# A change to a kernel

A Trainium2 kernel in raw Bass. Each change is traced through the code before it is run; then its result is given, and at the end why.

## The inputs

From the reference program:

~~~python
kernel_name = 'mk_conv_attn_hybrid_d4_conv_nhwc768_r4_7e69f8'
~~~

The reference program's inputs, by name, type and shape:

~~~text
x: float32 [8, 16, 16, 192]
L0_conv_qkv_w: float32 [192, 576]
L0_conv_qkv_b: float32 [576]
L0_conv_proj_w: float32 [192, 192]
L0_conv_proj_b: float32 [192]
L0_conv_rel_pos_h: float32 [27, 16]
L0_conv_rel_pos_w: float32 [27, 16]
L0_conv_norm1_w: float32 [192]
L0_conv_norm1_b: float32 [192]
L0_conv_norm2_w: float32 [192]
L0_conv_norm2_b: float32 [192]
L0_conv_fc1_w: float32 [192, 768]
L0_conv_fc1_b: float32 [768]
L0_conv_fc2_w: float32 [768, 192]
L0_conv_fc2_b: float32 [192]
L1_conv_w_qkv: float32 [192, 576]
L1_conv_b_qkv: float32 [576]
L1_conv_w_proj: float32 [192, 192]
L1_conv_b_proj: float32 [192]
L1_conv_rel_pos_h: float32 [63, 16]
L1_conv_rel_pos_w: float32 [63, 16]
L2_attn_W_kqv: float32 [192, 576]
L2_attn_b_kqv: float32 [576]
L2_attn_W_proj: float32 [192, 192]
L2_attn_b_proj: float32 [192]
L2_ffn_router_w: float32 [8, 192]
L2_ffn_w1: float32 [8, 512, 192]
L2_ffn_w2: float32 [8, 192, 512]
L3_attn_w_qkv: float32 [192, 576]
L3_attn_w_out: float32 [192, 192]
L3_attn_b_out: float32 [192]
L3_ffn_w_router: float32 [4, 192]
L3_ffn_gamma1: float32 [192]
L3_ffn_beta1: float32 [192]
L3_ffn_w1: float32 [1344, 192]
L3_ffn_b1: float32 [1344]
L3_ffn_w2: float32 [384, 960]
L3_ffn_b2: float32 [384]
~~~

## The kernel

This version passes the check below. Parts that the changes do not touch are left out, as marked.

~~~python
from contextlib import ExitStack
import numpy as np
import concourse.bass as bass
from concourse import mybir
F32 = mybir.dt.float32
BF16 = mybir.dt.bfloat16
ALU = mybir.AluOpType
ACT = mybir.ActivationFunctionType
AX = mybir.AxisListType
B, HH, WW, D = 8, 16, 16, 192
NTOK = HH * WW
HEADS, HD = 12, 16
QUADS, QH = 3, 4
IMGS = 2
TURNS = B // IMGS
T = IMGS * NTOK
TT = T // 128
CH = 96
WS = 14
# ... lines 20 to 29 left out
PLACES = B * NTOK // 128
ALL = TURNS * TT
LATE = ALL - TT
FIRST = (2 * LATE * 128 - E2 * 127) // 128
REST = TILES - FIRST
SAFE = FIRST + 2 * TT + E2 - 1
# ... lines 36 to 40 left out
VW = 2 * HD
WL = 2 * QUADS * 128 + D
WD = 4 * 128 + D
class Attn:
    def __init__(self, name, scale, rel=0, pad=False, causal=False, merge=False):
        self.name, self.scale, self.rel, self.pad, self.causal = name, scale, rel, pad, causal
        self.dense = not rel
        self.rows_of = (0, 0, 1) if self.dense else (0, 1, 2)
        self.mark = (HD, 0, HD) if self.dense else (HD, HD, HD)
        self.noted = (0, 2, 0) if self.dense else (0, 1, 0)
        self.values_at = 4 * 128 if self.dense else 6 * 128
        kinds = ("pads", "full") if pad else ("full",)
        self.units = [(kind, 2 * s + k) for s in range(QUADS) for kind in kinds for k in range(2)]
        self.per = 2 * len(kinds)
# ... lines 55 to 66 left out
        self.maxima = [late + units[:1] for late, units in zip(held, firsts)]
        self.front = {u: 2 * i for units in firsts for i, u in enumerate(units)}
        self.back = {u: 2 - 2 * i for units in seconds for i, u in enumerate(units)}
        self.last = {b: max([u for u, c in self.front.items() if c == b], default=-1) for b in (0, 2)}
L0 = Attn("l0", HD ** -0.5, rel=WS, pad=True, merge=True)
L1 = Attn("l1", HD ** -0.5, rel=HH, merge=True)
L2 = Attn("l2", HD ** -0.5, causal=True, merge=True)
L3 = Attn("l3", D ** -0.5)
L4 = Attn("l4", HD ** -0.5)
LAYERS = L0, L1, L2, L3
PAIRS = 6
# ... lines 78 to 84 stand in the diff
WITH_B1_NEXT = "nSncSncTSncnWnScWTScSVTcSncSVScnVcnWcc"
WITH_B1_HIDDEN = "nScnhSchTSchWhScWTScSVTcSncWSVScnVcnWcc"
WITH_B2_HIDDEN = "SchShTShcWhScTScSVTScSVScV"
WITH_B2_NEXT = "ScnSnTSncWnScTScSVTScSVScV"
FIRST_HOPS = 6
ROWS_A = 8
TILE_ORDER = "ccPcMcMcMcMcMcM" + "rM" * 7 + "M" * (TILES - 15) + "nnMM"
class Signals:
    def __init__(self, nc, ctx, loop, names, per):
        self.sem = {n: ctx.enter_context(nc.semaphore(f"{loop}_{n}")) for n in names}
        self.per = {n: per.get(n, 1) for n in names}
        self.made = dict.fromkeys(names, 0)
class Port:
    def __init__(self, signals):
        self.s = signals
        self.seen = dict.fromkeys(signals.sem, 0)
        self.base = dict(self.seen)
        self.stage(0, 0)
        self.starting = True
    def stage(self, turn, coming=None, rounds=0, looping=False):
        self.turn, self.coming, self.rounds, self.looping = turn, coming, rounds, looping
        self.starting = False
        self.seen["dve_step"] = 0
    def next(self, name, n=1):
        self.seen[name] += n
        return self.s.sem[name], self.rounds * self.s.per[name] + self.seen[name]
    def passed(self, name, n):
        self.seen[name] += n
    def mark(self):
        self.base = dict(self.seen)
    def behind(self, name, n):
        return self.base[name] + n > self.seen[name]
    def to(self, name, n):
        return self.next(name, self.base[name] + n - self.seen[name])
    def ended(self, names, n):
        for name in names:
            self.seen[name] = self.base[name] + n
    def adds(self, name):
        self.s.made[name] += self.looping
        return self.s.sem[name], 1
    def own(self, name):
        self.seen[name] += 1
        return self.s.sem[name], self.seen[name]
# ... lines 128 to 140 stand in the diff
    at = dict.fromkeys("STVW", 0)
    for piece in plan:
        if piece in at:
            attend(piece, at[piece])
            at[piece] += 1
        elif sides[piece] is not None:
            next(sides[piece], None)
def start_a(q, run, jobs):
    first, a1, a2, a3 = jobs
    for _ in first(q, 0):
        pass
    run(q, L0, 0, START_A, n=first(q, 1))
def round_a(q, run, jobs, more):
# ... lines 154 to 161 stand in the diff
def start_b(q, run, jobs, ahead=None):
    first, hidden, b1, b2 = jobs
    started = ahead or [first(q, im) for im in range(IMGS)]
    for _ in started[0]:
        pass
    for _ in range(FIRST_HOPS):
        next(started[1], None)
    run(q, L3, 0, PLAIN, n=started[1])
def tiles(plan, begin, tile, **sides):
    k = 0
    for piece in plan:
        if piece == "P":
            begin()
        elif piece == "M":
            tile(k)
            k += 1
        elif sides[piece] is not None:
            next(sides[piece], None)
    assert k == TILES
def round_b(q, run, jobs, more):
    first, hidden, b1, b2 = jobs
    ahead = [first(q, im) if more else None for im in range(IMGS)]
    run(q, L3, 1, WITH_B1_NEXT, c=b1(q, 0), n=ahead[0])
    run(q, L4, 0, WITH_B1_HIDDEN, c=b1(q, 1), n=ahead[1], h=hidden(q, 0))
    run(q, L4, 1, WITH_B2_HIDDEN, c=b2(q, 0), h=hidden(q, 1))
    if more:
        run(q, L3, 0, WITH_B2_NEXT, c=b2(q, 1), n=ahead[1])
# ... lines 189 to 197 left out
    for hs, ws, at in parts:
# ... lines 199 to 206 left out
def program(nc, a, out, per):
    with ExitStack() as ctx:
        def sb(name, *shape, dt=F32):
            return ctx.enter_context(nc.sbuf_tensor(name, list(shape), dt))
        def sem(name):
            return ctx.enter_context(nc.semaphore(name))
        xall = sb("xall", 128, TURNS * TT, D)
        x = sb("x", 128, TT, D + 1)
        xn = sb("xn", 128, TT, D + 1)
        ou = sb("ou", 128, QUADS, NTOK)
        att = sb("att", 128, 2, D + 1)
        xt = sb("xt", CH + 1, 2, T)
        xp = sb("xp", CH + 1, 2, NTOK)
        qn = sb("qn", 128, QUADS, NTOK)
        qt = sb("qt", 128, IMGS, QUADS, NTOK)
        kz = sb("kz", 128, IMGS, QUADS, NTOK)
        qm = sb("qm", 128, QUADS, NTOK)
        relt = sb("relt", 128, IMGS, QUADS, NTOK)
        v = sb("v", 128, IMGS, 2, HEADS, VW)
# ... lines 226 to 232 stand in the diff
        halves = sb("halves", 128, 4)
        turned_row = sb("turned_row", 128, 4, dt=mybir.dt.int32)
        pall = sb("pall", 128, TURNS * TT, E2)
        stats = sb("stats", 128, TT, 6)
        mv = sb("mv", 128, TT, 2)
        ve = sb("ve", 128, 4)
# ... lines 239 to 243 left out
        gl = sb("gl", 128, TT, E2)
        ge = sb("ge", 128, TT, E2)
        gm = sb("gm", 128, TT)
        gs = sb("gs", 128, TT)
# ... lines 248 to 264 left out
        kpad = zone[:, z0:z0 + 3 * NPAD].rearrange("p (s k) -> p s k", s=QUADS)
# ... lines 266 to 277 left out
        seen, lens, own0, ends, room, base, hop, own, at, early = (small[:, 32 * n:32 * n + 32] for n in range(10))
# ... lines 279 to 281 left out
        lx = zone[:, z0:z0 + 772].rearrange("p (i d) -> p i d", i=TT)
        xg = zone[:, z0 + 772:z0 + 1544].rearrange("p (i d) -> p i d", i=TT)
        yb = zone[:, z0 + 1544:z0 + 2312].rearrange("p (i d) -> p i d", i=TT)
        lw = sb("lw", 128, max(3 * 2 * WL, E2 * 4 * D))
        wp = sb("wp", CH + 1, len(LAYERS), 2, D)
        late = sb("late", 128, 4 * WL)
        lw2 = late[0:CH + 1, 0:4 * WD].rearrange("p (l c n) -> p l c n", l=2, c=2)
        xl = late[:, 0:ALL * (D + 1)].rearrange("p (i d) -> p i d", i=ALL)
        q3, k3 = (lw[:, i * 1536:(i + 1) * 1536].rearrange("p (i s t) -> p i s t", i=IMGS, s=QUADS) for i in range(2))
        v3 = lw[:, 3072:4608].rearrange("p (i k h d) -> p i k h d", i=IMGS, k=2, h=HEADS)
        bufs = {n: (qt, kz, v) for n in ("l0", "l1", "l2")} | {"l3": (q3, k3, v3), "l4": (qt, kz, v)}
        moms = sb("moms", 128, 2, TT, 6)
        mvs = sb("mvs", 128, 2, TT, 2)
        ves = sb("ves", 128, 2, TT)
        rstds2 = sb("rstds2", 128, 2, TT)
# ... lines 297 to 308 left out
        gy = rw[:, 4608:4608 + 4 * TT * D].rearrange("p (b k i d) -> p b k i d", b=2, k=2, i=TT)
        picks = sb("picks", 128, 2, ALL, E2)
        both = sb("both", 128, ALL, E2)
# ... lines 312 to 329 left out
        ident = sb("ident", 128, 128)
# ... lines 331 to 336 left out
        ps = ctx.enter_context(nc.psum_tensor("ps", [128, 8, 512], F32))
# ... lines 338 to 341 left out
        stored = sem("stored")
        sa = Signals(nc, ctx, "a", NAMES, per.get("a", {}))
# ... lines 344 to 352 left out
        placed_rows = nc.dram_tensor("rows_by_expert", ((PLACES * E2 + E2 - 1) * 128, D), F32, kind="Internal").ap()
        sbb = Signals(nc, ctx, "b", NAMES_B, per.get("b", {}))
# ... lines 355 to 359 left out
        loads_qkv = even([(ident[:, :], a["ident"]), (cols[:, :, :], a["cols"]), (one16[:, :], a["one16"]), (keyed[:, :], a["keyed"]), (halves[:, :], a["halves"]), (wts["l0"], a["lw0"])])
# ... lines 361 to 369 left out
        def turn_x(t):
            return xall[:, bass.ds(t * TT, TT), :]
        def image_x(t, im):
            return xall[:, bass.ds(t * TT + im * 2, 2), :]
        block = ctx.enter_context(nc.Block())
        @block.sync
        def _(sp):
            tokens = a["x"].rearrange("(t p) d -> p t d", p=128)
            sp.dma_start(xall[:, 0:TT, :], tokens[:, 0:TT, :]).then_inc(ld_x, 16)
            for dst, src in loads_qkv:
                sp.dma_start(dst, src).then_inc(ld_qkv, 16)
            for dst, src in loads_rel:
                sp.dma_start(dst, src).then_inc(ld_rel, 16)
            for dst, src in loads_rest:
                sp.dma_start(dst, src).then_inc(ld_rest, 16)
            sp.dma_start(xall[:, TT:, :], tokens[:, TT:, :]).then_inc(ld_x_rest, 16)
            sp.wait_ge(blank, 1)
            for e in range(E2):
                rows = placed_rows[e * PLACES * 128:(e + 1) * PLACES * 128, :]
# ... lines 389 to 398 stand in the diff
                if k >= 4:
                    sp.wait_ge(turned, k - 3)
                place = sp.value_load(table[0:1, 0, k:k + 1], min_val=0, max_val=(PLACES * E2 + E2 - 2) * 128)
                sp.dma_start(xin[k % 4], placed_rows[bass.ds(place, 128), :]).then_inc(tile_in[k % 4], 16)
                if k >= 4:
                    sp.wait_ge(up_mm, k - 3)
                row = sp.value_load(table[0:1, 2, k:k + 1], min_val=0, max_val=CH * (E2 - 1))
                sp.dma_start(moe1[:, k % 4, :, :], a["moe1"][bass.ds(row, CH), :, :]).then_inc(w_in[k % 4], 16)
            for k in range(FIRST):
                fetch(k)
            sp.wait_ge(tabled, 2)
            sp.wait_ge(scattered, 16 * 2 * ALL)
            for k in range(FIRST, TILES):
                fetch(k)
                if k == FIRST + 4:
                    for dst, src in loads_b:
                        sp.dma_start(dst, src).then_inc(ld_b, 16)
            sp.wait_ge(down_mm, TILES)
# ... lines 417 to 426 stand in the diff
            def mm(o, w, m, start=True, stop=True):
                return pe.matmul(o, w, m, start=start, stop=stop)
            def fill(o):
                mm(o.rearrange("p (f k) -> p f k", f=2), ident[:, :], ident[:, :].unsqueeze(1).to_broadcast([128, 2, 128]))
            def paired(q, l, im):
                qb, kb, vb = bufs[l.name]
                n = len(l.units)
                valued = []
                def first_scores(u, at):
                    kind, i = l.units[u]
                    b = l.front[u]
                    s = i // 2
                    for j in range(2):
                        r0 = 32 * (2 * (i % 2) + j)
                        r, rr = slice(r0, r0 + 32), slice(r0, r0 + 32)
                        if kind == "pads":
                            o = ps[:, b + j, 0:NPAD]
                            if at == 0:
                                last = mm(o, qb[r, im, s, 128:NTOK], kpad[r, s, :], True, False)
# ... lines 446 to 448 left out
                        half = at // 2 if l.rel else at
                        hs = slice(half * 128, half * 128 + 128)
                        o = ps[:, b + j, half * NTOK:(half + 1) * NTOK]
                        if l.causal:
                            last = pe.matmul(ps[:, b + j, half * 128:half * 256 + 128], qb[r, im, l.rows_of[s], hs],
                                             kb[r, im, s, 0:128 + 128 * half], start=False, stop=True,
                                             skip_group_check=True)
                        elif l.rel and at % 2:
                            last = mm(o, relt[rr, im, s, hs], es[l.name][rr, :], False, True)
                        else:
                            last = mm(o, qb[r, im, l.rows_of[s], hs], kb[r, im, s, :], True, not l.rel)
                    return last
                def second_scores(u, at):
                    kind, i = l.units[u]
                    b = l.back[u]
                    s = i // 2
                    for j in range(2):
                        r0 = 32 * (2 * (i % 2) + j)
                        r, rr = slice(r0, r0 + 32), slice(r0, r0 + 32)
                        half = at // 2 if l.rel else at
                        if kind == "pads":
                            ks = slice(half * BLOCK, (half + 1) * BLOCK)
                            o = ps[0:BLOCK, b + j, half * EDGE:(half + 1) * EDGE]
                            if at % 2 == 0:
                                last = mm(o, kpad[r, s, ks], qm[r, s, INNER:], True, False)
# ... lines 474 to 476 left out
                        hs = slice(half * 128, half * 128 + 128)
                        o = ps[:, b + j, half * NTOK:(half + 1) * NTOK]
                        if l.causal:
                            last = pe.matmul(ps[:, b + j, half * NTOK:NTOK + half * 128], kb[r, im, s, hs],
                                             qm[r, s, half * 128:NTOK], start=False, stop=True, skip_group_check=True)
                        elif l.rel and at % 2:
                            last = mm(o, es[l.name][rr, hs], relt[rr, im, s, :], False, True)
                        else:
                            last = mm(o, kb[r, im, s, hs], qm[r, s, :], True, not l.rel)
# ... lines 486 to 491 left out
                def scores(k):
                    fronts, backs = l.tokens[k]
                    for u in fronts:
                        same = [x for x in range(u) if l.front[x] == l.front[u]]
                        if same and q.behind("max_done", same[-1] + 1):
                            pe.wait_ge(*q.to("max_done", same[-1] + 1))
                    for u in backs:
                        s = u // l.per + 1
                        if q.behind("shift_done", s):
                            pe.wait_ge(*q.to("shift_done", s))
                        top = l.last[l.back[u]] + 1
                        if q.behind("max_done", top):
                            pe.wait_ge(*q.to("max_done", top))
                        same = [x for x in range(u) if l.back[x] == l.back[u]]
                        if same and q.behind("exp_done", same[-1] + 1):
                            pe.wait_ge(*q.to("exp_done", same[-1] + 1))
# ... lines 508 to 515 left out
                    for at in range(max(parts1 + parts2)):
                        for u, parts in zip(fronts, parts1):
                            if at < parts:
                                last = first_scores(u, at)
                                if at == parts - 1:
                                    last.then_inc(*q.adds("sc_mm"))
                        for u, parts in zip(backs, parts2):
                            if at < parts:
# ... lines 524 to 535 stand in the diff
                    bank, t0 = (4, s * NTOK) if s < 2 else (5, NTOK)
                    for k in range(2):
                        c0 = 128 * k if l.causal else 0
                        for j in range(QH):
                            last = mm(ps[32 * j:32 * j + 32, bank, t0 + c0:t0 + NTOK], vb[:, im, k, s * QH + j, :],
                                      pk[:, (2 * s + j // 2) % 4, j % 2, k, 0:NTOK - c0], k == 0, k == 1)
                        if l.pad and k == 0:
                            for block in range(2):
                                for j in range(QH):
                                    mm(ps[32 * j:32 * j + 32, bank, t0 + INNER:t0 + NTOK], vpad[:, s * QH + j, :],
                                       pkp[:, (2 * s + j // 2) % 4, j % 2, block, :], False, False)
                    last.then_inc(*q.adds("pv_mm"))
                def warm():
                    if len(valued) < 2:
                        fill(ps[:, 4, NTOK:T])
                    elif len(valued) == 2:
                        fill(ps[:, 5, NTOK:T])
                    else:
                        fill(ps[:, 2, 0:NTOK])
                def piece(kind, k):
                    if kind == "S":
                        if k == 0:
                            if l.rel:
                                pe.wait_ge(*q.next("strips_ready"))
                            if l.pad:
                                pe.wait_ge(*q.next("packed"))
# ... lines 562 to 572 stand in the diff
                            q.ended(("max_done", "exp_done"), n)
                            q.ended(("shift_done",), QUADS)
                return piece
            def run(q, l, im, plan, **sides):
                play(plan, paired(q, l, im), **sides)
            def flip(q, z, im):
                for c in range(2):
                    for i in range(2):
                        last = pe.transpose(ps[0:CH + 1, 6 + c, i * 128:(i + 1) * 128],
                                            z[:, 2 * im + i, c * CH:c * CH + CH + 1], ident[:, :])
# ... lines 583 to 594 left out
            def qkv_a(q, l, im):
# ... lines 596 to 623 left out
                for half in range(2):
                    pe.wait_ge(*q.next("k12_ready" if half else "q2k0_ready"))
                    fill(ps[:, 7 - half, 0:NTOK])
                    o = ps[:, 7 - half, 0:QUADS * 128].rearrange("p (s h w) -> p s h w", s=QUADS, h=8)
                    for k in range(8):
                        at = 8 * half + k
                        for j in range(QH):
# ... lines 631 to 638 left out
            def first_a(q, im):
                yield
                yield
                if q.starting and not im:
                    pe.wait_ge(ld_qkv, 16 * len(loads_qkv))
                    for _ in range(3):
                        fill(ps[:, 4, NTOK:T])
# ... lines 646 to 649 left out
                for c in range(2):
                    for i in range(2):
                        last = pe.transpose(ps[0:CH + 1, 6 + c, i * 128:(i + 1) * 128],
                                            xn[:, rows_in + i, c * CH:c * CH + CH + 1], ident[:, :])
                last.then_inc(*q.adds("n_turned"))
                yield
                if q.starting and not im:
                    for _ in range(4):
                        fill(ps[:, 4, NTOK:T])
                pe.wait_ge(*q.next("n_xt0"))
                pe.wait_ge(*q.next("n_xt1"))
                yield from qkv_a(q, L0, im)
# ... lines 662 to 699 left out
            def chain_a1(q, im):
                yield from back(q, im, "after qkv")
                yield from project(q, L0, im)
# ... lines 703 to 763 left out
            def first_b(q, im):
# ... lines 765 to 783 left out
                quad_b(L3, xp, 1, q_bank, NTOK).then_inc(*q.adds("n_q_mm"))
# ... lines 785 to 791 left out
                quad_b(L3, xp, 3, k_bank, NTOK).then_inc(*q.adds("n_k_mm"))
                yield
                if not im:
                    pe.wait_ge(*q.next("n_q_ready"))
                    pe.wait_ge(*q.next("n_k_ready"))
                    yield
                value_rows(L3, xp, v_bank).then_inc(*q.adds("n_v_mm"))
                yield
                if im:
                    pe.wait_ge(*q.next("n_k_ready"))
                pe.wait_ge(*q.next("n_v_ready"))
# ... lines 803 to 816 left out
            def back(q, im, free):
# ... lines 818 to 821 left out
                pe.wait_ge(*q.next("at_ready"))
# ... lines 823 to 826 left out
                last.then_inc(*q.adds("back_mm"))
# ... lines 828 to 832 left out
            def chain_b1(q, im):
# ... lines 834 to 864 left out
                quad_b(L4, xi, 1, 6, NTOK).then_inc(*q.adds("q_mm"))
                quad_b(L4, xi, 2, 7, 0)
                quad_b(L4, xi, 3, 7, NTOK).then_inc(*q.adds("k_mm"))
                yield
                pe.wait_ge(*q.next("q_ready"))
                value_rows(L4, xi, 6).then_inc(*q.adds("v_mm"))
# ... lines 871 to 960 left out
        def _(act):
            def paired(q, l):
                n = len(l.units)
                def exponents(b):
                    kind, i = l.units[b]
                    c = l.back[b]
                    if q.behind("st_mm", b + 1):
                        act.wait_ge(*q.to("st_mm", b + 1))
                    if i >= 4:
                        if q.behind("pv_mm", (i - 4) // 2 + 1):
                            act.wait_ge(*q.to("pv_mm", (i - 4) // 2 + 1))
# ... lines 972 to 980 left out
                    act.activation(dst, src, ACT.Exp).then_inc(*q.adds("exp_done"))
                def piece(kind, k):
# ... lines 983 to 987 left out
                    elif kind == "V" and k == QUADS - 1:
                        act.wait_ge(*q.to("pv_mm", QUADS))
# ... lines 990 to 994 left out
                        ins.then_inc(*q.adds("at_ready"))
# ... lines 996 to 998 left out
            def run(q, l, im, plan, **sides):
                play(plan, paired(q, l), **sides)
# ... lines 1001 to 1019 left out
            def qkv_a(q, l, im):
                if l.dense:
# ... lines 1022 to 1026 left out
                    keep_values(v[:, im, :, :, 0:HD], ps[:, 6, 0:2 * D]).then_inc(*q.adds("v_ready"))
# ... lines 1028 to 1041 left out
                keep_values(v[:, im, :, :, 0:HD], ps[:, 7, 0:2 * D]).then_inc(*q.adds("v_ready"))
# ... lines 1043 to 1103 left out
            def first_b(q, im):
# ... lines 1105 to 1118 left out
                dense_keys(L3, k3[:, im], ps[:, k_bank, :]).then_inc(*q.adds("n_k_ready"))
# ... lines 1120 to 1123 left out
                keep_values(v3[:, im, :, :, 0:HD], ps[:, v_bank, 0:2 * D]).then_inc(*q.adds("n_v_ready"))
# ... lines 1125 to 1133 left out
            def chain_b1(q, im):
# ... lines 1135 to 1146 left out
                dense_keys(L4, kz[:, im], ps[:, 7, :]).then_inc(*q.adds("k_ready"))
                yield
                act.wait_ge(*q.next("v_mm"))
                keep_values(v[:, im, :, :, 0:HD], ps[:, 6, 0:2 * D]).then_inc(*q.adds("v_ready"))
# ... lines 1151 to 1167 left out
            def keep(k):
# ... lines 1169 to 1172 left out
                act.dma_start(placed_rows[bass.ds(place, 128), :], yst[:, k % 4, :]).then_inc(tile_out[k % 4], 16)
# ... lines 1174 to 1196 left out
        def _(pool):
# ... lines 1198 to 1203 left out
            def gather(turn, images=range(IMGS)):
                if turn >= 2:
                    pool.wait_ge(combined, IMGS * (turn - 1))
                    pool.wait_ge(sbb.sem["choice_mm"], 2 * IMGS * (turn - 1))
# ... lines 1208 to 1230 left out
            def add_bias(q, im):
                dst = x[:, 2 * im:2 * im + 2, 0:D]
                pool.wait_ge(sa.sem["rows_ready"], ROWS_A * q.turn + 2 * im + 1)
# ... lines 1234 to 1248 left out
            def round_a(q, more):
                for im in range(IMGS):
# ... lines 1251 to 1255 left out
                    if not more and im == 0:
                        pool.wait_ge(sa.sem["pv_mm"], QUADS * (6 * (TURNS - 1) + 2))
# ... lines 1258 to 1271 left out
            pool.memset(late[:, :], 0.0).then_inc(blank, 1)
            pool.wait_ge(set_up, 1)
            q = Port(sa)
# ... lines 1275 to 1277 left out
            for t in range(TURNS - 1):
                q.stage(t, t + 1)
                round_a(q, True)
            q.stage(TURNS - 1)
# ... lines 1282 to 1285 left out
            q = Port(sbb)
# ... lines 1287 to 1293 left out
            for t in range(TURNS - 1):
# ... lines 1295 to 1298 left out
                if t + 2 < TURNS:
                    gather(t + 2)
            q.stage(TURNS - 1)
# ... lines 1302 to 1304 left out
        def _(dve):
# ... lines 1306 to 1333 left out
            def divide(q):
                dve.wait_ge(*q.next("back_mm"))
                z = ps[:, 6:8, 0:QUADS * 128].rearrange("p i (h d) -> p i h d", h=HEADS)
                dve.reciprocal(rsum[:, :, :], z[:, :, :, HD]).then_inc(*q.adds("dve_step"))
                dve.wait_ge(*q.own("dve_step"))
                dve.tensor_tensor(att[:, :, 0:D].rearrange("p i (h d) -> p i h d", h=HEADS), z[:, :, :, 0:HD],
                                  rsum[:, :, :].unsqueeze(3).to_broadcast([128, 2, HEADS, HD]),
                                  ALU.mult).then_inc(*q.adds("div_done"))
            def position_sums(q, l, im):
                if l.pad and q.starting and im == 0:
                    dve.wait_ge(ld_rel, 16 * len(loads_rel))
                    dve.tensor_copy(tri16[:, :], tri[:, :])
                    dve.tensor_copy(ident16[:, :], ident[:, :])
                    dve.tensor_scalar(kpad, kpad, L0.scale, one16[:, 0:1], ALU.mult, ALU.add).then_inc(const_ready, 1)
# ... lines 1348 to 1352 left out
                for half in range(2):
                    dve.wait_ge(*q.next("rel_mm"))
                    if half:
                        dve.wait_ge(*q.next("half_kept"))
                    bank = ps[:, 7 - half, 0:QUADS * 128]
                    z = bank.rearrange("p (s h w) -> p s h w", s=QUADS, h=8)
                    turned_z = bank.rearrange("p (s w h) -> p s h w", s=QUADS, h=HH)
                    lines = slice(8 * half, 8 * half + 8)
                    if l.pad:
                        n = 8 - 2 * half
                        upto = slice(8 * half, 8 * half + n)
# ... lines 1364 to 1368 left out
                        if half:
# ... lines 1370 to 1372 left out
                        if half:
# ... lines 1374 to 1379 left out
                    ins.then_inc(*q.adds("strips_ready" if half else "half_kept"))
                    yield
            def qkv_a(q, l, im):
# ... lines 1383 to 1394 left out
                dve.tensor_scalar(kz[:, im, 0, :], ps[:, 7, NTOK:T], l.scale, one16[:, 0:1], ALU.mult, ALU.add)
# ... lines 1396 to 1401 left out
            def paired(q, l, im):
                qb = bufs[l.name][0]
                n = len(l.units)
                def row_max(u):
                    if q.behind("sc_mm", u + 1):
                        dve.wait_ge(*q.to("sc_mm", u + 1))
                    kind, i = l.units[u]
                    s, j0, b = i // 2, 2 * (i % 2), l.front[u]
                    if kind == "pads":
# ... lines 1411 to 1417 stand in the diff
                    else:
                        ins = dve.tensor_reduce(at, ps[:, b:b + 2, :].rearrange("p j (f k) -> p j f k", f=2), AX.X, ALU.max,
                                                negate=True)
# ... lines 1421 to 1433 stand in the diff
                        if k == 0:
                            q.mark()
                        for u in l.maxima[k]:
                            row_max(u)
# ... lines 1438 to 1445 stand in the diff
            def residual(q, name, bank, im):
                dve.wait_ge(*q.next(name))
                dst = x[:, 2 * im:2 * im + 2, 0:D]
                return dve.tensor_tensor(dst, ps[:, bank, 0:2 * D].rearrange("p (i d) -> p i d", i=2), dst, ALU.add)
            def first_residual(q, im):
                dve.wait_ge(*q.next("proj_mm"))
# ... lines 1452 to 1485 left out
            def by_row(dst, z, which):
                rows = turned_row[:, which:which + 1].unsqueeze(2).unsqueeze(3)
                return dve.copy_predicated(dst, rows.to_broadcast(list(dst.shape)), z)
# ... lines 1489 to 1491 left out
            def normalise(q, part, im, src, dst, to=None):
                dve.wait_ge(*q.next(("rstd_ready", "n_rstd")[part]))
                to = im if to is None else to
                for i in range(2):
                    k = 2 * im + i
                    ins = dve.tensor_scalar(dst[:, 2 * to + i, 0:D], src[:, k, 0:D], mvs[:, part, k, 0:1],
                                            rstds2[:, part, k:k + 1], ALU.subtract, ALU.mult)
                return ins
            def first_a(q, im):
                dve.sem_inc(*q.adds("waited"))
                moments(q, 1, im, turn_x(q.coming), 1e-5)
                yield
                dve.sem_inc(*q.adds("waited"))
                normalise(q, 1, im, turn_x(q.coming), xn, 1 - im).then_inc(*q.adds("n_rows"))
# ... lines 1506 to 1510 left out
                ins.then_inc(*q.adds("n_xt1"))
                yield
                yield from qkv_a(q, L0, im)
            def chain_a1(q, im):
# ... lines 1515 to 1526 left out
                choosing = choose(0, LATE, 1) if q.turn == TURNS - 1 and im == 0 else iter(())
# ... lines 1528 to 1556 left out
                routed = q.turn == TURNS - 1 and im == 0
# ... lines 1558 to 1571 left out
                yield from qkv_a(q, L1, im)
# ... lines 1573 to 1581 left out
            def kept(q):
                if q.turn == 0:
                    dve.wait_ge(zeroed, 16 * (E2 + 1))
                return xl[:, q.turn * TT:(q.turn + 1) * TT, :]
# ... lines 1586 to 1637 left out
            def first_table():
# ... lines 1639 to 1648 left out
                some, mark = flags[:, 0:FIRST, 0:E2], marks[:, 0:FIRST, 0:E2]
# ... lines 1650 to 1697 left out
            def chain_a2(q, im):
# ... lines 1699 to 1706 left out
                if q.turn == TURNS - 1:
                    next(first_listed, None)
                yield
                if q.turn == TURNS - 1:
# ... lines 1711 to 1713 left out
                yield from qkv_a(q, L2, im)
            def chain_a3(q, im):
# ... lines 1716 to 1723 left out
                dve.tensor_tensor(pall[:, bass.ds(q.turn * TT + 2 * im, 2), :], ge[:, 2 * im:2 * im + 2, :], r,
# ... lines 1725 to 1727 left out
            def first_b(q, im):
                dve.sem_inc(*q.adds("waited"))
                dve.wait_ge(gathered[q.coming % 2][im], 16 * 4 * (q.coming // 2 + 1))
                for k in range(2):
                    for i in (2 * im, 2 * im + 1):
                        t = q.coming * TT + i
                        ins = dve.scalar_tensor_tensor(out=xall[:, t, :], in0=gy[:, q.coming % 2, k, i, :],
                                                       scalar=share[:, k, t:t + 1], in1=xall[:, t, :], op0=ALU.mult,
# ... lines 1736 to 1738 left out
                moments(q, 1, im, turn_x(q.coming), 1e-5)
                yield
                dve.sem_inc(*q.adds("waited"))
                normalise(q, 1, im, turn_x(q.coming), xn).then_inc(*q.adds("n_rows"))
# ... lines 1743 to 1838 left out
            dve.memset(ones16[:, :], 1.0)
            for e in range(E2):
                dve.memset(order[:, e:e + 1], float(E2 - e))
            for z in (x, xn, att):
                dve.memset(z[:, :, D:D + 1], 1.0)
            dve.memset(xt[CH:CH + 1, 0, :], 0.0)
            dve.memset(xp[CH:CH + 1, 0, :], 0.0)
# ... lines 1846 to 1852 stand in the diff
            dve.wait_ge(rows_known, 1)
            dve.wait_ge(ld_x, 16)
            jobs = first_a, chain_a1, chain_a2, chain_a3
            q = Port(sa)
            start_a(q, run, jobs)
            dve.wait_ge(ld_rest, 16 * len(loads_rest))
            dve.wait_ge(ld_x_rest, 16)
            for t in range(TURNS - 1):
                q.stage(t, t + 1)
                dve.sem_clear(q.s.sem["dve_step"])
                round_a(q, run, jobs, True)
            q.stage(TURNS - 1)
            dve.sem_clear(q.s.sem["dve_step"])
            round_a(q, run, jobs, False)
            def route():
                dve.wait_ge(sa.sem["turn_end"], TURNS * IMGS)
# ... lines 1869 to 1913 left out
            qb = Port(sbb)
            begun = [first_b(qb, im) for im in range(IMGS)]
            normed_rows = norms()
            tiles(TILE_ORDER, begin, tile, c=chain_a3(q, 1), r=route(), n=normed_rows)
            q = qb
            for z in (lx, xg):
                dve.memset(z[:, :, D:D + 1], 1.0)
            dve.memset(v3[:, :, :, :, HD:VW], 1.0)
# ... lines 1922 to 1928 left out
            start_b(q, run, jobs, begun)
# ... lines 1930 to 1933 left out
            for t in range(TURNS - 1):
                q.stage(t, t + 1)
                dve.sem_clear(q.s.sem["dve_step"])
                round_b(q, run, jobs, True)
            q.stage(TURNS - 1)
            dve.sem_clear(q.s.sem["dve_step"])
            round_b(q, run, jobs, False)
        return {"a": sa.made, "b": sbb.made}
def dense_weights(w, b):
    o = np.zeros((CH + 1, 2, WD), np.float32)
    qk = o[:, :, 0:4 * 128].reshape(CH + 1, 2, 2, 2, QH, 2, HD)
    def put(dst, z):
        z = z.reshape(-1, 2, QUADS, QH, HD)
        for s, (block, half) in enumerate(((0, 0), (0, 1), (1, 0))):
            dst[:, :, block, :, half, :] = z[:, :, s]
    for c in range(2):
        rows = slice(c * CH, (c + 1) * CH)
        put(qk[0:CH, c], w[rows, 0:2 * D])
        o[0:CH, c, 4 * 128:] = w[rows, 2 * D:3 * D]
# ... lines 1953 to 1956 left out
def attention_weights(w, b):
    o = np.zeros((CH + 1, 2, WL), np.float32)
    qk = o[:, :, 0:2 * QUADS * 128].reshape(CH + 1, 2, 2, HEADS, 32)
    for c in range(2):
        rows = slice(c * CH, (c + 1) * CH)
        qk[0:CH, c, :, :, 0:HD] = w[rows, 0:2 * D].reshape(CH, 2, HEADS, HD)
        qk[0:CH, c, 0, :, HD:] = qk[0:CH, c, 0, :, 0:HD]
        o[0:CH, c, 768:] = w[rows, 2 * D:3 * D]
    if b is not None:
        qk[CH, 1, :, :, 0:HD] = b[0:2 * D].reshape(2, HEADS, HD)
        qk[CH, 1, 0, :, HD:] = qk[CH, 1, 0, :, 0:HD]
# ... lines 1968 to 1975 left out
def rel_weights(rh, rw, n):
    o = np.zeros((QH, 2, HD, n, QH, 2, RR), np.float32)
    idx = np.arange(n)[:, None] - np.arange(n)[None, :] + n - 1
    for j in range(QH):
        for axis, table in enumerate((rh, rw)):
            o[j, axis, :, :, j, axis, 0:n] = table[idx].transpose(2, 0, 1)
    return o.reshape(128, -1)
def strips(z):
    return np.tile(z.reshape(2 * RR, -1), (QH, 1)).astype(np.float32)
# ... lines 1985 to 2021 left out
def kernel(**inputs):
# ... lines 2023 to 2065 left out
    per = {}
    for _ in range(2):
        nc = bacc.Bacc("TRN2", target_bir_lowering=False, num_devices=1)
        aps = {n: nc.dram_tensor("in_" + n, z.shape, F32, kind="ExternalInput").ap() for n, z in a.items()}
        out = nc.dram_tensor("out", (B * NTOK, D), F32, kind="ExternalOutput").ap()
        per = program(nc, aps, out, per)
    r = run(nc, [{"in_" + n: z for n, z in a.items()}], core_ids=[0])
    return r.results[0]["out"].reshape(B, HH, WW, D)
~~~

## The check

Each version is built for the chip and then run in the instruction-level simulator with its race detector on. The run must end, and the outputs must be finite and agree with the reference within bounds. A version can fail by a data race, a semaphore race, a deadlock, NaN or inf, wrong values, a read of memory that it has not written, or a refusal by the build. The simulator fills memory that was never written with NaN and refuses most reads of bytes that still belong to an earlier tile. The race detector takes semaphore waits and drains, with what follows from them, as order. Queue order serves between TensorE's matmuls and transposes, except in the row-tile case below; on another engine it does not order a compute instruction's write after an earlier compute instruction's read, whatever the distance. It also counts as data races, when nothing orders them, two engines on one PSUM bank and 32-partition quadrant, reads included; two matmuls from different row tiles of one tiling mode into one bank and quadrant; and two Pool instructions in which different Q7 cores both read or both write the same 16 partitions, the cores being counted from each operand's start partition. A wait on an engine's compute instruction covers its earlier compute instructions. Most reads of SBUF or PSUM bytes last written under another tensor's name are refused, padding included.

## Change 1, to the kernel above

~~~diff
--- before.py
+++ after.py
@@ -78,7 +78,8 @@
 START_A = "SnSnSnTnSnSnSnTSnSVSnSTSnSVSnV"
 WITH_A1_L0 = "SScWcScTcScWWScScTccScSVcScScWTWcWcSccSVScccVccc"
 WITH_A1_L1 = "ScScTWSccSTWcWScVTcccScccScVcWcVWcccccccc"
-WITH_A2 = "ScSTcWSccTSWcWSVcTSccScVcV"
+WITH_A2_L1 = "ScSTcWSccTSWcWSVcTSccScVcV"
+WITH_A2_L2 = "ScSTcWSccTSWcWSVcTSccScVcV"
 WITH_A3_L2 = "ScScTWSccTSWcnVScWTcWnSWcnSVnnnnVnnWnn"
 WITH_A3_L0 = "SccScSWTcSWWnWcSWncScTcnSnSnSnSVSTnnSnSVnnV"
 PLAIN = "SnSnWTSnWSWTSWSVTSWSVSWV"
@@ -128,13 +129,13 @@
 NAMES = ["dve_step", "var_ready", "rstd_ready", "gvar_ready", "grstd_ready", "rows_ready", "turned", "xt_ready",
          "xt0_ready", "xt1_ready", "q01_mm", "q01_half", "q2k0_mm", "k12_mm", "v_mm", "q01_ready", "q2k0_ready", "k12_ready",
          "v_ready", "q_mm", "k_mm", "q_ready", "k_ready", "rel_mm", "rows_set", "half_kept", "strips_ready", "packed", "n_var", "n_rstd", "n_rows", "n_turned", "n_xt0",
-         "n_xt1", "sc_mm", "max_done", "neg_mm", "shift_done", "st_mm", "exp_done", "pv_mm", "at_ready", "back_mm",
+         "n_xt1", "sc_mm", "max_done", "neg_turned", "neg_in", "shift_done", "st_mm", "exp_done", "pv_mm", "at_ready", "back_mm",
          "div_done", "proj_mm", "fc1_mm", "h_ready", "fc2_mm", "stat_ready", "stat_mm", "gate_mm", "gate_in",
          "gate_exp", "turn_end", "waited"]
 NAMES_B = ["dve_step", "pool_step", "var_ready", "rstd_ready", "rows_ready", "y_normed", "y_ready", "xg_ready", "turned", "xt_ready",
            "q_mm", "k_mm", "v_mm", "q_ready", "k_ready", "v_ready",
            "n_var", "n_rstd", "n_rows", "n_turned", "n_xt", "n_q_mm", "n_k_mm", "n_v_mm", "n_q_ready",
-           "n_k_ready", "n_v_ready", "sc_mm", "max_done", "neg_mm", "shift_done", "st_mm", "exp_done",
+           "n_k_ready", "n_v_ready", "sc_mm", "max_done", "neg_turned", "neg_in", "shift_done", "st_mm", "exp_done",
            "pv_mm", "at_ready", "back_mm", "div_done", "proj_mm", "ffn2_mm", "fc1_mm", "h_ready", "gate_mm", "gate_in",
            "gate_exp", "choice_in", "choice_mm", "side_free", "turn_end", "waited"]
 def play(plan, attend, **sides):
@@ -154,8 +155,8 @@
     first, a1, a2, a3 = jobs
     run(q, L0, 1, WITH_A1_L0, c=a1(q, 0))
     run(q, L1, 0, WITH_A1_L1, c=a1(q, 1))
-    run(q, L1, 1, WITH_A2, c=a2(q, 0))
-    run(q, L2, 0, WITH_A2, c=a2(q, 1))
+    run(q, L1, 1, WITH_A2_L1, c=a2(q, 0))
+    run(q, L2, 0, WITH_A2_L2, c=a2(q, 1))
     run(q, L2, 1, WITH_A3_L2, c=a3(q, 0), n=first(q, 0) if more else None)
     if more:
         run(q, L0, 0, WITH_A3_L0, c=a3(q, 1), n=first(q, 1))
@@ -226,7 +227,9 @@
         ring = sb("ring", 128, 4 * 1024)
         pk = ring[:, :].rearrange("p (i j k q) -> p i j k q", i=4, j=2, k=2)
         pkp = sb("pkp", BLOCK, 4, 2, 2, EDGE)
-        neg = sb("neg", 128, 3, 2, 128)
+        negq = sb("negq", 128, QUADS, 32)
+        negt = sb("negt", 128, QUADS, 32)
+        neg = sb("neg", 128, 3, NTOK)
         negp = sb("negp", 128, 2, QH)
         one16 = sb("one16", 128, 1)
         keyed = sb("keyed", 128, 5)
@@ -389,10 +392,27 @@
                 sp.dma_start(rows.rearrange("(p n) d -> p (n d)", p=128), late[:, 0:PLACES * D]).then_inc(zeroed, 16)
             sp.dma_start(placed_rows[PLACES * E2 * 128:, :].rearrange("(p n) d -> p (n d)", p=128), late[:, 0:(E2 - 1) * D])\
                 .then_inc(zeroed, 16)
+            def shifts(q, l):
+                q.mark()
+                for s in range(QUADS):
+                    sp.wait_ge(*q.to("neg_turned", s + 1))
+                    rows = neg[l.mark[s]:l.mark[s] + 97:32, l.noted[s], :].rearrange("j (f b r) -> j f b r", f=2, b=4)
+                    for b in range(4):
+                        sp.dma_start(rows[:, :, b, :], negt[32 * b:32 * b + 2 * QH, s, :])                            .then_inc(q.adds("neg_in")[0], 16)
+                q.ended(("neg_turned",), QUADS)
+            q = Port(sa)
+            shifts(q, L0)
+            for t in range(TURNS):
+                for l in (L0, L1, L1, L2):
+                    shifts(q, l)
+                if t < TURNS - 1:
+                    shifts(q, L2)
+                    shifts(q, L0)
             sp.wait_ge(sa.sem["proj_mm"], (TURNS - 1) * 3 * IMGS + 2 * IMGS)
             sp.dma_start(moe2[:, 0:EARLY * 4 * D], a["moe2"][:, 0:EARLY * 4 * D]).then_inc(ld_moe, 16)
             sp.wait_ge(sa.sem["v_mm"], TURNS * 3 * IMGS)
             sp.dma_start(moe2[:, EARLY * 4 * D:], a["moe2"][:, EARLY * 4 * D:]).then_inc(ld_moe, 16)
+            shifts(q, L2)
             sp.wait_ge(tabled, 1)
             sp.wait_ge(scattered, 16 * 2 * LATE)
             def fetch(k):
@@ -417,10 +437,16 @@
             sp.wait_ge(gathered[0][IMGS - 1], 16 * 4)
             for dst, src in loads_ffn:
                 sp.dma_start(dst, src).then_inc(ld_ffn, 16)
-            with sp.Fori(0, TURNS) as t:
+            q = Port(sbb)
+            shifts(q, L3)
+            for t in range(TURNS):
+                for l in (L3, L4, L4):
+                    shifts(q, l)
+                if t < TURNS - 1:
+                    shifts(q, L3)
                 sp.wait_ge(sbb.sem["turn_end"], (t + 1) * IMGS)
-                sp.dma_start(out.rearrange("(t p) d -> p t d", p=128)[:, bass.ds(t * TT, TT), :],
-                             turn_x(t)).then_inc(stored, 16)
+                sp.dma_start(out.rearrange("(t p) d -> p t d", p=128)[:, t * TT:(t + 1) * TT, :],
+                             xall[:, t * TT:(t + 1) * TT, :]).then_inc(stored, 16)
             sp.wait_ge(stored, 16 * TURNS)
         @block.tensor
         def _(pe):
@@ -524,12 +550,6 @@
                                 last = second_scores(u, at)
                                 if at == parts - 1:
                                     last.then_inc(*q.adds("st_mm"))
-                def shift(s):
-                    if q.behind("max_done", l.per * (s + 1)):
-                        pe.wait_ge(*q.to("max_done", l.per * (s + 1)))
-                    for half in range(2):
-                        last = pe.transpose(ps[:, 5, half * 128:half * 128 + 128], neg[:, l.noted[s], half, :], ident[:, :])
-                    last.then_inc(*q.adds("neg_mm"))
                 def values(s):
                     if q.behind("exp_done", l.per * (s + 1)):
                         pe.wait_ge(*q.to("exp_done", l.per * (s + 1)))
@@ -562,11 +582,9 @@
                                 pe.wait_ge(const_ready, 1)
                             q.mark()
                         scores(k)
-                    elif kind == "T":
-                        shift(k)
                     elif kind == "W":
                         warm()
-                    else:
+                    elif kind == "V":
                         values(k)
                         valued.append(k)
                         if k == QUADS - 1:
@@ -1411,7 +1429,8 @@
                         dve.tensor_reduce(negp[:, s % 2, j0:j0 + 2], ps[:, b:b + 2, 0:NPAD], AX.X, ALU.max, negate=True)\
                             .then_inc(*q.adds("max_done"))
                         return
-                    at = neg[:, l.noted[s]].rearrange("p f (j c) -> p j f c", j=QH)[:, j0:j0 + 2, :, l.mark[s]]
+                    heads = negq[:, s, 0:2 * QH].rearrange("p (j f) -> p j f", f=2)
+                    at = heads[:, j0:j0 + 2, :]
                     if l.causal:
                         dve.tensor_reduce(at[:, :, 0], ps[:, b:b + 2, 0:128], AX.X, ALU.max, negate=True)
                         ins = dve.tensor_reduce(at[:, :, 1], ps[:, b:b + 2, 128:384], AX.X, ALU.max, negate=True)
@@ -1421,13 +1440,15 @@
                     if l.pad and j0:
                         ins.then_inc(*q.adds("dve_step"))
                         dve.wait_ge(*q.own("dve_step"))
-                        late = neg[:, s % 2, 1, :].rearrange("p (j c) -> p j c", j=QH)[:, :, HD]
+                        late = heads[:, :, 1]
                         ins = dve.tensor_tensor(late, late, negp[:, s % 2, :], ALU.min)
                     ins.then_inc(*q.adds("max_done"))
+                    if (u + 1) % l.per == 0:
+                        dve.wait_ge(*q.to("max_done", u + 1))
+                        dve.transpose(negt[:, s, :], negq[:, s, :]).then_inc(*q.adds("neg_turned"))
                 def shift(s):
-                    if q.behind("neg_mm", s + 1):
-                        dve.wait_ge(*q.to("neg_mm", s + 1))
-                    dve.tensor_tensor(qm[:, s, :], ps[:, 5, 0:NTOK], qb[:, im, l.rows_of[s], :], ALU.add)\
+                    dve.wait_ge(*q.to("neg_in", 16 * QH * (s + 1)))
+                    dve.tensor_tensor(qm[:, s, :], neg[:, l.noted[s], :], qb[:, im, l.rows_of[s], :], ALU.add)\
                         .then_inc(*q.adds("shift_done"))
                 def piece(kind, k):
                     if kind == "S":
@@ -1438,8 +1459,8 @@
                     elif kind == "T":
                         shift(k)
                         if k == QUADS - 1:
-                            q.ended(("sc_mm",), n)
-                            q.ended(("neg_mm",), QUADS)
+                            q.ended(("sc_mm", "max_done"), n)
+                            q.ended(("neg_in",), 16 * QH * QUADS)
                 return piece
             def run(q, l, im, plan, **sides):
                 play(plan, paired(q, l, im), **sides)
@@ -1846,7 +1867,8 @@
             dve.memset(gsc[CH:CH + 1, :], 1.0)
             dve.memset(gbi[CH:CH + 1, :], 0.0)
             dve.memset(gl[:, :, :], 0.0)
-            dve.memset(neg[:, :, :, :], 0.0)
+            dve.memset(neg[:, :, :], 0.0)
+            dve.memset(negq[:, :, :], 0.0)
             dve.memset(v[:, :, :, :, HD:VW], 1.0).then_inc(set_up, 1)
             dve.wait_ge(ld_qkv, 16 * len(loads_qkv))
             dve.tensor_copy(turned_row[:, :], halves[:, :]).then_inc(rows_known, 1)
~~~

### Trace

1. Hunks in order.
- The plan `WITH_A2` is split into two names with identical text; `round_a` is edited to match.
- `neg_mm` becomes `neg_turned` and `neg_in` in both name lists.
- `neg` [128,3,2,128] becomes `neg` [128,3,256], with new `negq` and `negt`, each [128,3,32].
- SP gains `shifts`: four DMAs per quad from `negt` into `neg`, +16 each on `neg_in`. Calls are placed in phases A and B, and the store loop is unrolled.
- PE loses `shift` (two transposes into bank 5, `neg_mm`).
- DVE `row_max` writes `negq`, waits on its own `max_done`, and transposes into `negt`. DVE `shift` adds `neg` from SBUF instead of bank 5.
- The memsets follow the new shapes.

2. Are the new names consistent? `WITH_A2_L1` and `WITH_A2_L2` are both used, and both hold the old string. No printed line uses `neg_mm` any more. PE's `piece` ignores "T", because "S", "W" and "V" are now tested explicitly.

3. Space: `neg` was 3·2·128·4 = 3072 bytes and still is. `negq` and `negt` add 384 bytes each, 768 together. The total cannot be formed from the printed lines, and the growth is small.

4. Layout. `heads` is `negq[:, s, 0:8]` with column 2j+f. The reduce output is [128, 2, 2] as (j, f), the shape the old `at` had. The Trainium skill's VectorE page says the DVE transpose works in independent 32×32 blocks, so `negt[32b+c, s, r] = negq[32b+r, s, c]`. The source `negt[32b:32b+8, s, :]` has c = 2j+f in order, 32 values each. The destination `rows[:, :, b, :]` is (j, f, r) at token 128f+32b+r. For j=1, f=1, b=2, r=5 the source is partition 67, value 5, which came from `negq` partition 69 column 3: half 1, token 69. The destination is column 128+64+5 = 197 = 128+69. It agrees.

5. Rows. With `l.mark[s]` = 16 the slice is 16:113:32, giving 16, 48, 80, 112. With mark 0 it is 0:97:32, giving 0, 32, 64, 96. The old PE transpose put column 32j+mark on that same row. Slot 2 serves only mark 0 and slots 0 and 1 only mark 16, so no stale row joins a quad's sum. Every other row keeps the zero from `dve.memset(neg[:, :, :], 0.0)`.

6. Are the operands legal? The destination steps partitions only in dim 0, with f and r inside the partition, which is the form the DMA rules want. Shapes are [4,2,32] against [8,32]: 256 elements each in matching order, but different rank. The Trainium skill does not say whether the builder accepts that; no printed DMA settles it. It stays a build risk. The fp32 transpose has both dims divisible by 32. `qm = neg + qb` has both inputs starting at partition 0.

7. First reads. The transpose reads all 32 columns of `negq`; columns 8 to 31 come from the memset. `dve.wait_ge(*q.to("max_done", u + 1))` covers earlier DVE writes, the memset and both reduces included. The pad `tensor_tensor` is covered too, as it carries the last `max_done`. For L0 `(u+1) % 4 == 0` hits only the full k=1 unit, so the early return for pads skips nothing.

8. Can a `neg_in` wait be met by another quad's increments? SP does not wait for `neg_in` between quads, so 48 from quad 0 plus 16 from quad 1 could make 64 if quad 1 were transposed before T0. `self.maxima` is `late + units[:1]`; the lines building `firsts` are left out. With at most two fronts per token, two S tokens hold at most u0, u1, u2 before T0, while quad 1 needs u3. Three tokens of L0 hold at most five maxima, while quad 1 needs eight.

9. The same for T1. In PLAIN, T1 follows the fourth S and T2 the sixth. Nine tokens for six fronts and six backs fit one front per token with backs three tokens later, so u3 precedes T1 and u5 comes after it. Seven tokens in WITH_A1_L1 fit u4 as the last maximum before T1. Under that reading DVE waits 64 before it makes quad 1 ready, 128 before quad 2, and 192 before the next run. Only one quad's four DMAs are then in flight, and the wait takes their full sum. The hidden lines leave a small doubt, for L0 as well.

10. Reuse of `neg`: quad 2 writes slot 0, which `shift(0)` read. SP's wait for `neg_turned` 3 is on a DVE transpose issued after that shift, and a wait on an engine's compute instruction covers its earlier compute instructions. `negt[:, s]` is rewritten in the next run after DVE has waited for all `neg_in`. `negq[:, s]` has the chain transpose, `neg_turned`, DMA, `neg_in`, DVE wait before the next reduce. Nothing rests on DVE queue order alone.

11. The waits removed with PE `shift`. `neg_mm` had also ordered the `qm[:, s]` write after the previous run's PE reads. Now the reduce waits `sc_mm` of the present run, posted after all the previous run's second scores on PE, and those reads are covered. PE's lost `max_done` wait is replaced by `shift_done`, which follows from it through the transpose and DMA. The waits on `top` and `same` remain. Bank 5 loses one writer and one reader; `values(2)` still waits `exp_done`.

12. Counters. DVE at T2 ends `max_done` at n and `neg_in` at 16·4·3 = 192; SP adds 3·4·16 = 192 per call. SP ends `neg_turned` at 3, and DVE adds 3. SP stays at `rounds` 0 and these DVE loops are Python loops, so cumulative values agree.

13. Does SP call `shifts` in the runs' order? In A: L0; then L0, L1, L1, L2, with L2, L0 while more turns follow; the last L2 stands after the `moe2` loads. This equals `start_a` and `round_a`. Before that last L2, SP waits `proj_mm` 18+4 = 22 and `v_mm` 24. The last of those belong to the L1 projections and L2's values, made by a2 during the run before. None needs the pending shift. The fetches come after, and tiles begin after that run.

14. In B: L3; then L3, L4, L4, and L3 if more, as in `round_b`. The `turn_end` wait comes after the run carrying `b2(q, 1)`. Its printed plan gives seven c steps, as for image 0, so SP is free for the next run unless an unseen step defers `turn_end`. The initial loads and `zeroed` stand before any shift. No cycle shows. Store slices equal the old `ds` slices.

15. Weighing: the riskiest new access is the DMA from `negt` into `neg` under shared `neg_in`. It is closed by `q.to("neg_in", 16 * QH * (s + 1))` together with the places of T in the plans. Remaining risks are the rank difference of the DMA operands (build) and the hidden token lists (semaphore race). The printed lines point to a version that should pass.

Verdict before the run: it passes the check (chance of passing: 75 in 100).

### Result

The version failed with a data race.

~~~text
PsumBankConflict: PSUM bank conflict (core 0): PE WRITE(ps) and the earlier DVE READ(ps) both use PSUM bank 1, partitions 0-31, and nothing orders them: the earlier instruction is DVE instruction #1356 and engine PE is only synchronized with DVE instructions through #1355.
Prior Instruction I-18122 : DVE TensorReduce wait:S[b_sc_mm]>=12 out=[dt.float32@negq_set+68:[[96, 128], [1, 4]]] in=[dt.float32@ps_set:[[4096, 128], [256, 4], [1, 256]]] op=AluOpType.max axis=AxisListType.X negate=True  update:S[b_max_done]++1
Current Instruction I-10690 :  PE Matmult out=[dt.float32@ps_set+512:[[4096, 128], [1, 192]]] in=[dt.float32@late_set+512:[[3840, 97], [1, 192]], dt.float32@xp_set:[[512, 97], [1, 128]]] start_tensor_calc=True stop_tensor_calc=False tile_size=(128, 128) tile_position=(0, 0) 
~~~

## Trying a fix

The DVE reduce reads PSUM banks 0 and 1 for u5: offset 68 in `negq` is quad 2, j0 = 2, and `b_sc_mm` 12 is the sixth score of B's second run. PE's matmul from `xp` writes 192 columns of bank 1, so it is `value_rows(L3, xp, v_bank)`, likely in the "n" after the seventh S of `WITH_B1_NEXT`. The deleted PE `shift` waited `max_done` 6 at T2, before that "n". Its supposed substitute, `shift_done` 3, guards units 4 and 5, whose back scores likely start at the eighth S. Step 11 counted scores only, not the side matmuls. PE gets the maxima wait back at every T; placing it in `piece` serves all plans and layers without restoring the transposes.

~~~diff
--- before.py
+++ after.py
@@ -583,4 +583,7 @@
                             q.mark()
                         scores(k)
+                    elif kind == "T":
+                        if q.behind("max_done", l.per * (k + 1)):
+                            pe.wait_ge(*q.to("max_done", l.per * (k + 1)))
                     elif kind == "W":
                         warm()
~~~

At T2 PE again waits for all six maxima, so the reduce of bank 1 precedes the side matmul. The count and place are those of the deleted `shift`, and DVE posts these maxima before its own T, so no cycle is expected. The remaining risk is on DVE: its lost `neg_mm` wait also covered PE's earlier reads, and a left-out DVE write may have leaned on it. Later B runs were not yet shown clean. Chance of passing: 77 in 100.

The patched version passed the check.

The pass confirms that the wait at T closes the reported race; the patched version was not run on a chip. "Step 11 counted scores only" is too narrow: that step also treats bank 5 and `values(2)`. The two "likely" places rest on left-out token lists and `first_b` lines. The run did not show whether T0 and T1 need the wait. As before change 1, PE's side steps after a T no longer overlap that quad's maxima; the other engines get no new wait.

## Why change 1 failed

The rule is the check's own: PE and DVE may not use one PSUM bank and quadrant unordered. What protected these lines was `pe.wait_ge(*q.to("max_done", l.per * (s + 1)))` in PE's old `shift`, which side matmuls inherited.

A chip could be harmed: the Trainium skill's PSUM page says that two engines on one bank and quadrant at the same time raise `PSUM_COLLISION`, and that a colliding read returns mostly wrong data. The write could also replace scores before their maximum is taken.

The trace in hindsight. Step 11 went wrong: "PE's lost `max_done` wait is replaced by `shift_done`, which follows from it through the transpose and DMA." The implication orders PE only after PE has waited on `shift_done`, and `scores` does that only when backs of that quad begin. The step considered `qm` and bank 5, not the side generators.

The printed code showed enough to raise this. The removed wait named all maxima of a quad. `WITH_B1_NEXT` has `TcSn` at its third T, and `first_b` writes through `q_bank`, `k_bank` and `v_bank`, though the lines that set these banks are left out. Step 2 noted that PE's `piece` now ignores "T" but drew nothing from it.

Step 6 left the DMA's rank difference as a build risk; the build accepted it. Step 9's claim for `WITH_A1_L1` rests on token lists that it did not derive. Step 14 miscounted: `WITH_B2_NEXT` and `WITH_B2_HIDDEN` each hold six c steps, not seven; the failure does not turn on it. Step 15 concluded that the version should pass, and its list of remaining risks left out the side matmuls. It ranked the shared `neg_in` as riskiest. That scheme is unchanged in the patched version, which passed, so it was not a fault for this check.

To carry over. When a change removes a block from one engine, ask of each wait in that block which later instructions on that engine rested on it, interleaved side work included, and check that a substitute wait is executed before the first of them, not merely that it implies the old one.
